# A change to a kernel

A Trainium2 kernel in raw Bass. Each change is traced through the code before it is run; then its result is given, and at the end why.

## The inputs

From the reference program:

~~~python
kernel_name = 'mk_flamingo_gated_d1_seqx_r4_45ca6b'
~~~

The reference program's inputs, by name, type and shape:

~~~text
x: float32 [4, 512, 512]
ctx_512: float32 [4, 64, 128]
g_xattn: float32 [1]
g_ffn: float32 [1]
L0_xattn_Wq: float32 [2048, 512]
L0_xattn_w_kc_q: float32 [16, 128, 384]
L0_xattn_w_kc_kv: float32 [16, 128, 128]
L0_xattn_W_qr: float32 [16, 384, 64]
L0_xattn_W_kr: float32 [16, 128, 64]
L0_xattn_Wo: float32 [512, 2048]
L0_ffn_wq_gate: int32 [1408, 512]
L0_ffn_s_gate: float32 [1408]
L0_ffn_wq_up: int32 [1408, 512]
L0_ffn_s_up: float32 [1408]
L0_ffn_wq_down: int32 [512, 1408]
L0_ffn_s_down: float32 [512]
~~~

## The kernel

This version passes the check below. Parts that the changes do not touch are left out, as marked.

~~~python
import concourse.bass as bass
from concourse import mybir
from contextlib import ExitStack
FP32 = mybir.dt.float32
FP16 = mybir.dt.float16
INT32 = mybir.dt.int32
ALU = mybir.AluOpType
ACT = mybir.ActivationFunctionType
AX = mybir.AxisListType
RMAX = bass.bass_isa.ReduceOp.max
P = 128
B, S, D = 4, 512, 512
H, L = 16, 64
DK = 128
DC = 128
CQ = 384
R = 64
HID = 1408
DCH = D // P
QCH = CQ // P
JCH = HID // P
TPB = S // P
NT = B * TPB
PAIRS = H // 2
BL = B * L
HL = H * L
EPS = 1e-5
ZERO_POINT = 128.0
X_SCALE = 256.0
P_SCALE = 4096.0
TOP = 32768.0
EXACT = 2048.0
TINY = 1e-30
DOWN_J = (3, 3, 3, 2)
PIECES = 3 * 4
# ... lines 36 to 38 left out
def piece_width(n):
    return HID if n < 8 else DOWN_J[n - 8] * D
def t2_at(h):
    return (h // 4) * 4 + (h % 2) * 2 + (h // 2) % 2
def gated_block(nc, x_d, ctx_d, ctx_swapped_d, cos_d, sin_d, gx_d, gf_d, wq_d, wkcq_d, wkckv_d,
                wqr_d, wkr_d, wo_d, wg_d, wu_d, wd_d, sg_d, su_d, sd_d, out_d):
    ctx = ExitStack()
    with ctx:
        def sb(name, shape, dt):
            return ctx.enter_context(nc.sbuf_tensor(name, shape, dt))
        def sem(name):
            return ctx.enter_context(nc.semaphore(name))
        g_region = sb("g_region", [P, 2 * DCH * B * HL], FP16)
        v_region = sb("v_region", [P, PAIRS * 2 * B * D], FP16)
        x_res = sb("x_res", [P, NT, D], FP32)
        work = sb("work", [P, 8192], FP32)
        ident = sb("ident", [P, P], FP32)
        kvt = sb("kvt", [P, BL], FP32)
        down_row = sb("down_row", [P, D], FP32)
        sg = sb("sg", [P, JCH], FP32)
        su = sb("su", [P, JCH], FP32)
# ... lines 60 to 65 stand in the diff
        ln_bias = sb("ln_bias", [P, NT], FP32)
        newton = sb("newton", [P, 3, TPB], FP32)
        spare = sb("spare", [P, TPB * D], FP32)
        row_max = sb("row_max", [P, 2, H], FP32)
        row_sum = sb("row_sum", [P, 2, H], FP32)
        row_inv = sb("row_inv", [P, 2, H], FP32)
        part_max = sb("part_max", [P, 20], FP32)
# ... lines 73 to 78 stand in the diff
        v_all = v_region[:, :].rearrange("p (q s b n) -> p q s b n", q=PAIRS, s=2, b=B)
        g32 = g_region[:, :].bitcast(FP32)
        at = 0
# ... lines 82 to 87 left out
        wkckv = g32[:, at:at + H * DK]
        at += H * DK
        ctx_t = g32[:, at:at + BL]
# ... lines 91 to 96 stand in the diff
        t2 = work[:, 0:H * BL]
        ex = [work[:, i * HL:(i + 1) * HL] for i in range(2)]
        x2t = work[:, 2048:4096].bitcast(FP16).rearrange("p (s c t) -> p s c t", s=2, c=DCH)
        u_t = work[:, 4096:8192]
        a1t = work[:, 4096:4096 + PAIRS * DK].rearrange("p (q k) -> p q k", q=PAIRS)
        pt = work[:, 4096:6144].bitcast(FP16).rearrange("p (i s q t) -> p i s q t", i=2, s=2, q=PAIRS)
        xn = [work[:, 6144 + i * D:6144 + (i + 1) * D] for i in range(2)]
        xt = work[:, 7168:8192].bitcast(FP16).rearrange("p (i s c t) -> p i s c t", i=2, s=2, c=DCH)
# ... lines 105 to 110 stand in the diff
            return g_region[:, k * B * HL:k * B * HL + HOLE]
        def w_hi(n):
# ... lines 113 to 118 stand in the diff
        widest = HOLE // 2
        h_all = v_region[:, PIECES * widest:PIECES * widest + 2 * JCH * S] \
            .rearrange("p (s j t) -> p s j t", s=2, j=JCH)
        w_tmp = v_region[:, PIECES * widest + 2 * JCH * S:PIECES * widest + 2 * JCH * S + 2 * widest].bitcast(FP32)
        ffn_src = [wg_d[:, c, :] for c in range(DCH)] + [wu_d[:, c, :] for c in range(DCH)]
        ffn_src += [wd_d[:, sum(DOWN_J[:k]) * D:sum(DOWN_J[:k + 1]) * D] for k in range(4)]
        psum = ctx.enter_context(nc.psum_tensor("psum", [P, 4096], FP32))
        def slot(n):
            return psum[:, (n % 4) * 1024:(n % 4 + 1) * 1024]
# ... lines 128 to 130 left out
        out_ps = psum[:, 3072:3584]
        xt_ps = psum[:, 3584:4096]
        def gate_ps(j):
# ... lines 134 to 144 stand in the diff
            return sc[:, i:i + 1]
        w_scale = sc[:, 20:23]
        w_inv = sc[:, 23:26]
# ... lines 148 to 151 left out
        keys_loaded = [sem(f"keys_loaded{g}") for g in range(4)]
        wkckv_loaded = sem("wkckv_loaded")
        wq_loaded = [sem(f"wq_loaded{g}") for g in range(4)]
# ... lines 155 to 161 stand in the diff
        rope_step = sem("rope_step")
        kv_ready = sem("kv_ready")
        kr_filled = sem("kr_filled")
        kr_copied = sem("kr_copied")
        a1_filled = sem("a1_filled")
        a1_copied = sem("a1_copied")
# ... lines 168 to 172 left out
        g_hi_ready = sem("g_hi_ready")
        g_lo_ready = sem("g_lo_ready")
        v_filled = sem("v_filled")
# ... lines 176 to 181 stand in the diff
        g_scales_ready = sem("g_scales_ready")
        v_scales_ready = sem("v_scales_ready")
        ffn_scales_ready = sem("ffn_scales_ready")
        big_ready = sem("big_ready")
        tanh_ready = sem("tanh_ready")
        stats_ready = sem("stats_ready")
        meanvar_ready = sem("meanvar_ready")
        x1_stats_ready = sem("x1_stats_ready")
        x1_meanvar_ready = sem("x1_meanvar_ready")
        ln_step = sem("ln_step")
        ln_ready = sem("ln_ready")
# ... lines 193 to 196 left out
        scores_ready = sem("scores_ready")
        row_max_ready = sem("row_max_ready")
        shifted_ready = sem("shifted_ready")
# ... lines 200 to 208 left out
        piece_maxed = sem("piece_maxed")
        piece_cast = sem("piece_cast")
# ... lines 211 to 213 left out
        xn2_ready = sem("xn2_ready")
        x2t_filled = sem("x2t_filled")
        x2t_hi_ready = sem("x2t_hi_ready")
        x2t_lo_ready = sem("x2t_lo_ready")
        gate_filled = sem("gate_filled")
        up_filled = sem("up_filled")
        silu_ready = sem("silu_ready")
        hidden_ready = sem("hidden_ready")
# ... lines 222 to 225 left out
        out_ready = sem("out_ready")
        SLOT_U = PAIRS // 4
        SLOT_V = SLOT_U + H // 4
# ... lines 229 to 237 stand in the diff
            return x_res[:, bass.ds(t, 1), :].rearrange("p a n -> p (a n)")
        block = ctx.enter_context(nc.Block())
        @block.sync
        def _(sp):
            sp.dma_start(ctx_t, ctx_d).then_inc(ctx_loaded, 16)
            sp.dma_start(ctx_s, ctx_swapped_d).then_inc(ctx_loaded, 16)
            sp.dma_start(cos_t, cos_d).then_inc(ctx_loaded, 16)
            sp.dma_start(sin_t, sin_d).then_inc(ctx_loaded, 16)
            sp.dma_start(wkr, wkr_d).then_inc(wkr_loaded, 16)
            sp.dma_start(wkckv, wkckv_d).then_inc(wkckv_loaded, 16)
            for g in range(4):
                sp.dma_start(wo[:, 4 * g:4 * g + 4], wo_d[:, 4 * g:4 * g + 4]).then_inc(wo_loaded[g], 16)
            sp.dma_start(gx[:, :], gx_d.partition_broadcast(P)).then_inc(params_loaded, 16)
            sp.dma_start(gf[:, :], gf_d.partition_broadcast(P)).then_inc(params_loaded, 16)
            sp.dma_start(sg[:, :], sg_d).then_inc(params_loaded, 16)
            sp.dma_start(su[:, :], su_d).then_inc(params_loaded, 16)
            sp.dma_start(down_row[:, :], sd_d.partition_broadcast(P)).then_inc(params_loaded, 16)
            for g in range(4):
                sp.dma_start(wqr[:, 4 * g:4 * g + 4], wqr_d[:, 4 * g:4 * g + 4]).then_inc(keys_loaded[g], 16)
                sp.dma_start(wkcq[:, 4 * g:4 * g + 4], wkcq_d[:, 4 * g:4 * g + 4]).then_inc(keys_loaded[g], 16)
            for g in range(4):
                sp.dma_start(wq[:, 4 * g:4 * g + 4], wq_d[:, 4 * g:4 * g + 4]).then_inc(wq_loaded[g], 16)
            sp.wait_ge(g_scales_ready, 1)
# ... lines 261 to 272 stand in the diff
                sp.wait_ge(piece_cast, PIECES)
                sp.wait_ge(piece_maxed, PIECES)
# ... lines 275 to 281 stand in the diff
                    sp.dma_start(out_d[:, bass.ds(b * TPB + i, 1), :], o_sb[i].rearrange("p (a n) -> p a n", a=1)) \
                        .then_inc(out_stored[i], 16)
            for i in range(TPB):
                sp.wait_ge(out_stored[i], 16 * (B + 1))
        @block.gpsimd
        def _(pool):
# ... lines 288 to 299 left out
                    .then_inc(probs_ready, 1)
            with pool.Fori(0, B - 1) as g:
                for k in range(TPB):
# ... lines 303 to 309 stand in the diff
                        probabilities((B - 1) * TPB + k, k % 2)
            pool.wait_ge(tensor_max, 6)
            nc.gpsimd.partition_all_reduce(all_max[:, 4:8], tens_max[:, 4:8], P, RMAX).then_inc(max_shared, 1)
            pool.wait_ge(big_ready, 1)
            again = pool.value_load(big[0:1, 0:1], min_val=0, max_val=1)
            with pool.If(again != 0):
                pool.wait_ge(attn_ready, NT)
# ... lines 317 to 326 stand in the diff
                    pool.wait_ge(piece_scaled, n + 1)
                    nc.gpsimd.tensor_tensor(w_lo(n), w_tmp[:, 0:w], w_hi(n), ALU.subtract).then_inc(piece_split, 1)
            with pool.Fori(0, B) as b:
                for i in range(TPB):
                    pool.wait_ge(down_scaled, b * TPB + i + 1)
# ... lines 332 to 350 stand in the diff
            for k in range(4):
                act.wait_ge(t2_filled, k + 1)
                nc.scalar.activation(t2[:, k * 1024:(k + 1) * 1024], slot(SLOT_T2 + k), ACT.Copy) \
                    .then_inc(t2_copied, 1)
            def normalise(dst, t):
                return nc.scalar.activation(dst, x_tile(t), ACT.Identity, scale=ln_scale[:, bass.ds(t, 1)],
                                            bias=ln_bias[:, bass.ds(t, 1)])
            act.wait_ge(g_scales_ready, 1)
            for h in range(H):
                act.wait_ge(g_filled, h + 1)
                nc.scalar.activation(g_all[:, 0, :, :, h * L:(h + 1) * L].rearrange("p c b l -> p (c b) l"),
                                     slot(SLOT_G + h).rearrange("p (m l) -> p m l", l=L),
                                     ACT.Copy, scale=s1("g_up")).then_inc(g_hi_ready, 1)
# ... lines 364 to 369 left out
            def attention_period(i, k, scores, probs):
                if scores:
                    act.wait_ge(xt_filled, i + 2)
                    nc.scalar.activation(xt[:, (k + 1) % 2, 0].rearrange("p c t -> p (c t)"), xt_ps, ACT.Copy) \
                        .then_inc(xt_hi_ready, 1)
                if probs:
                    act.wait_ge(pt_filled, i)
                    nc.scalar.activation(pt[:, (k + 1) % 2, 0].rearrange("p q t -> p (q t)"), pt_ps, ACT.Copy,
                                         scale=P_SCALE).then_inc(pt_hi_ready, 1)
                if scores:
                    act.wait_ge(shifted_ready, i + 1)
                    nc.scalar.activation(ex[k % 2], ex[k % 2], ACT.Exp, scale=s1("exp_scale")) \
                        .then_inc(exp_ready, 1)
                    normalise(xn[k % 2], (i + 2) % NT).then_inc(xn_ready, 1)
            for k in range(TPB):
                if k == 2:
# ... lines 386 to 404 stand in the diff
            with act.Fori(0, B) as b:
                for j in range(JCH):
                    act.wait_ge(gate_filled, b * JCH + j + 1)
                    nc.scalar.activation(sil[j % 2], gate_ps(j), ACT.Silu, scale=sg[:, j:j + 1]) \
                        .then_inc(silu_ready, 1)
                    act.wait_ge(hidden_ready, b * JCH + j + 1)
                    nc.scalar.activation(h_all[:, 0, j, :], hid[j % 2], ACT.Copy).then_inc(h_hi_ready, 1)
                    if j in (1, 3, 5, 7):
                        i = j // 2
                        normalise(xn2[i], (b * TPB + TPB + i) % NT).then_inc(xn2_ready, 1)
                first_parts_of_x2t(b + 1, x2t_ps)
        @block.vector
        def _(dve):
# ... lines 418 to 420 left out
            nc.vector.tensor_tensor(by_batch(kvt[:, :]), by_batch(ctx_t),
                                    cos_t.unsqueeze(1).to_broadcast([P, B, L]), ALU.mult).then_inc(rope_step, 1)
            nc.vector.tensor_tensor(by_batch(ctx_s), by_batch(ctx_s),
                                    sin_t.unsqueeze(1).to_broadcast([P, B, L]), ALU.mult).then_inc(rope_step, 1)
            dve.wait_ge(rope_step, 2)
            nc.vector.tensor_tensor(kvt[:, :], kvt[:, :], ctx_s, ALU.add).then_inc(kv_ready, 1)
            maxed = [0]
            def max_of(src):
                nc.vector.tensor_reduce(part_max[:, maxed[0]:maxed[0] + 1], src, AX.X, ALU.max,
                                        apply_absolute_value=True).then_inc(piece_max, 1)
                maxed[0] += 1
            def max_of_four(k):
                dve.wait_ge(piece_max, maxed[0])
                nc.vector.tensor_reduce(tens_max[:, k:k + 1], part_max[:, 4 * k:4 * k + 4], AX.X, ALU.max) \
                    .then_inc(tensor_max, 1)
            steps = [0]
            def step(instruction):
# ... lines 438 to 496 stand in the diff
                var = meanvar[:, :, 1:2].rearrange("p t a -> p (t a)")
                done = [0]
                def after(instruction):
                    instruction.then_inc(ln_step, 1)
                    done[0] += 1
                    dve.wait_ge(ln_step, call * LN_STEPS + done[0])
                after(nc.vector.tensor_scalar(v, var, EPS, None, ALU.add))
                after(nc.vector.tensor_scalar(y.bitcast(INT32), v.bitcast(INT32), 1, None, ALU.logical_shift_right))
                after(nc.vector.tensor_scalar(y.bitcast(INT32), y.bitcast(INT32), -1.0, float(0x5F3759DF),
                                              ALU.mult, ALU.add))
                for _ in range(NEWTONS):
                    after(nc.vector.tensor_tensor(c, y, y, ALU.mult))
                    after(nc.vector.tensor_tensor(c, c, v, ALU.mult))
                    after(nc.vector.tensor_scalar(c, c, -0.5, 1.5, ALU.mult, ALU.add))
                    after(nc.vector.tensor_tensor(y, y, c, ALU.mult))
                after(nc.vector.tensor_scalar(scale, y, X_SCALE, None, ALU.mult))
                nc.vector.scalar_tensor_tensor(out=bias, in0=mean, scalar=-1.0, in1=scale,
# ... lines 514 to 525 stand in the diff
                    out=g_all[:, 1, :, :, h * L:(h + 1) * L].rearrange("p c b l -> p (c b) l"),
# ... lines 527 to 534 stand in the diff
                m = k % 2
                if scores:
                    dve.wait_ge(scores_ready, i + 1)
                    nc.vector.tensor_reduce(row_max[:, m, :], by_head(scores_ps(k)), AX.X, ALU.max) \
                        .then_inc(row_max_ready, 1)
                    dve.wait_ge(row_max_ready, i + 1)
                    nc.vector.tensor_tensor(by_head(ex[m]), by_head(scores_ps(k)),
                                            row_max[:, m, :].unsqueeze(2).to_broadcast([P, H, L]),
                                            ALU.subtract).then_inc(shifted_ready, 1)
                    dve.wait_ge(xt_hi_ready, i + 2)
                    nc.vector.tensor_tensor(xt[:, (k + 1) % 2, 1].rearrange("p c t -> p (c t)"), xt_ps,
                                            xt[:, (k + 1) % 2, 0].rearrange("p c t -> p (c t)"),
                                            ALU.subtract).then_inc(xt_lo_ready, 1)
                if probs:
                    dve.wait_ge(pt_hi_ready, i)
                    nc.vector.scalar_tensor_tensor(out=pt[:, (k + 1) % 2, 1].rearrange("p q t -> p (q t)"),
                                                   in0=pt_ps, scalar=P_SCALE,
                                                   in1=pt[:, (k + 1) % 2, 0].rearrange("p q t -> p (q t)"),
                                                   op0=ALU.mult, op1=ALU.subtract).then_inc(pt_lo_ready, 1)
                if scores:
                    dve.wait_ge(exp_ready, i + 1)
                    nc.vector.tensor_reduce(row_sum[:, m, :], by_head(ex[m]), AX.X, ALU.add) \
                        .then_inc(row_sum_ready, 1)
                    dve.wait_ge(row_sum_ready, i + 1)
                    nc.vector.reciprocal(row_inv[:, m, :], row_sum[:, m, :]).then_inc(row_inv_ready, 1)
                if attn:
                    dve.wait_ge(attn_ready, i - 1)
                    nc.vector.scalar_tensor_tensor(out=x_tile(i - 2), in0=out_ps, scalar=s1("attn_gain"),
                                                   in1=x_tile(i - 2), op0=ALU.mult, op1=ALU.add) \
# ... lines 564 to 579 stand in the diff
            nc.vector.tensor_tensor(xt[:, 0, 1].rearrange("p c t -> p (c t)"), xt_ps,
                                    xt[:, 0, 0].rearrange("p c t -> p (c t)"), ALU.subtract) \
# ... lines 582 to 590 stand in the diff
                    if k == 1:
                        batch_normalisation(g)
            for k in range(TPB):
# ... lines 594 to 598 left out
            def second_parts_of_x2t(b, ps):
                for i in range(TPB):
                    dve.wait_ge(x2t_hi_ready, b * TPB + i + 1)
                    nc.vector.tensor_tensor(x2t[:, 1, :, i * P:(i + 1) * P],
# ... lines 603 to 609 stand in the diff
                                    apply_absolute_value=True).then_inc(tensor_max, 1)
            dve.wait_ge(piece_maxed, PIECES)
            nc.vector.tensor_reduce(tens_max[:, 4:7], ffn_max[:, :].rearrange("p (m n) -> p m n", m=3),
                                    AX.X, ALU.max).then_inc(tensor_max, 1)
            dve.wait_ge(max_shared, 3)
            step(nc.vector.tensor_scalar(w_big, all_max[:, 4:7], EXACT - ZERO_POINT, None, ALU.is_gt))
            step(nc.vector.tensor_reduce(s1("t0"), w_big, AX.X, ALU.max))
            nc.vector.tensor_copy(big[:, :], s1("t0")).then_inc(big_ready, 1)
# ... lines 618 to 623 left out
            step(nc.vector.tensor_tensor(s1("t0"), w_bound[:, 0:1], w_bound[:, 1:2], ALU.mult))
            step(nc.vector.tensor_tensor(s1("t0"), s1("t0"), all_max[:, 7:8], ALU.mult))
# ... lines 626 to 656 left out
        def _(pe):
            pe.wait_ge(wkr_loaded, 16)
            pe.wait_ge(kv_ready, 1)
            for q in range(PAIRS):
                last = nc.tensor.matmul(psum[:, q * BL:(q + 1) * BL], wkr[:, q * P:(q + 1) * P], kvt[:, :],
                                        start=True, stop=True)
                if q % 4 == 3:
                    last.then_inc(kr_filled, 1)
            pe.wait_ge(wkckv_loaded, 16)
            for h in range(H):
                if h in (8, 12):
                    pe.wait_ge(kr_copied, h // 4 - 1)
                last = nc.tensor.matmul(slot(SLOT_U + h // 4)[:, (h % 4) * BL:(h % 4 + 1) * BL],
                                        wkckv[:, h * DK:(h + 1) * DK], kvt[:, :], start=True, stop=True)
# ... lines 671 to 689 stand in the diff
                for c in range(QCH):
                    for h in (2 * q, 2 * q + 1):
                        half = (h % 2) * R
                        last = nc.tensor.matmul(slot(SLOT_A1)[half:half + R, q * DK:(q + 1) * DK],
                                                wqr[:, h, c, :], wkcq[:, h, c, :],
                                                start=c == 0, stop=c == QCH - 1)
                if q % 4 == 3:
                    last.then_inc(a1_filled, 1)
# ... lines 698 to 705 stand in the diff
                                        krt[half:half + R, h // 2, :], start=True, stop=True)
                if h % 4 == 3:
                    last.then_inc(t2_filled, 1)
            for h in range(H):
                if h % 4 == 0:
                    pe.wait_ge(wq_loaded[h // 4], 16)
# ... lines 712 to 715 left out
                for c in range(DCH):
                    last = nc.tensor.matmul(slot(SLOT_G + h)[:, c * BL:(c + 1) * BL], wq[:, h, c * P:(c + 1) * P],
                                            t2[:, t2_at(h) * BL:(t2_at(h) + 1) * BL], start=True, stop=True)
                last.then_inc(g_filled, 1)
            def transpose_rows(dst, src):
                for c in range(DCH):
                    last = nc.tensor.transpose(dst[:, c * P:(c + 1) * P], src[:, c * P:(c + 1) * P], ident[:, :])
# ... lines 723 to 727 left out
            def attention_period(i, k, b, scores, probs, attn):
                if scores:
                    pe.wait_ge(xt_lo_ready, i + 1)
                    if not isinstance(i, int) or i >= 2:
                        pe.wait_ge(shifted_ready, i - 1)
                    m = k % 2
                    for c in range(DCH):
                        for sx, sy in ((0, 0), (0, 1), (1, 0)):
                            for n in range(HL // 512):
                                last = nc.tensor.matmul(scores_ps(k)[:, n * 512:(n + 1) * 512], xt[:, m, sx, c, :],
                                                        g_at(sy, c, b, n), start=c == 0 and sx + sy == 0,
                                                        stop=c == DCH - 1 and sx == 1)
                    last.then_inc(scores_ready, 1)
                    pe.wait_ge(xn_ready, i + 2)
                    transpose_rows(xt_ps, xn[(k + 1) % 2]).then_inc(xt_filled, 1)
                if probs:
                    pe.wait_ge(probs_ready, i)
                    if not isinstance(i, int) or i >= 2:
                        pe.wait_ge(pt_lo_ready, i - 1)
                    for q in range(PAIRS):
                        last = nc.tensor.transpose(pt_ps[:, q * P:(q + 1) * P],
                                                   ex[(k + 1) % 2][:, q * P:(q + 1) * P], ident[:, :])
                    last.then_inc(pt_filled, 1)
                if attn:
                    pe.wait_ge(pt_lo_ready, i - 1)
                    if not isinstance(i, int) or i >= 3:
                        pe.wait_ge(x1_ready, i - 2)
                    bb = b if k % TPB >= 2 else b - 1
                    for q in range(PAIRS):
                        for sx, sy in ((0, 0), (0, 1), (1, 0)):
                            last = nc.tensor.matmul(out_ps, pt[:, k % 2, sx, q, :], v_at(q, sy, bb),
                                                    start=q == 0 and sx + sy == 0,
                                                    stop=q == PAIRS - 1 and sx == 1)
                    last.then_inc(attn_ready, 1)
            pe.wait_ge(ident_ready, 1)
            pe.wait_ge(xn_ready, 1)
            pe.wait_ge(g_lo_ready, H - 3)
            transpose_rows(xt_ps, xn[0]).then_inc(xt_filled, 1)
            pe.wait_ge(g_lo_ready, H)
            for k in range(TPB):
                attention_period(k, k, 0, True, k >= 1, k >= 2)
            with pe.Fori(1, B) as g:
                for k in range(TPB):
                    attention_period(g * TPB + k, k, g, True, True, True)
# ... lines 772 to 781 stand in the diff
                    pe.wait_ge(x2t_lo_ready, b * TPB + TPB)
                    for j in range(JCH):
                        for first, ps, filled, freed in ((0, gate_ps(j), gate_filled, silu_ready),
                                                         (DCH, up_ps(j), up_filled, hidden_ready)):
                            if j >= 2:
                                pe.wait_ge(freed, b * JCH + j - 1)
                            for c in range(DCH):
                                for sx, w in parts:
                                    last = nc.tensor.matmul(ps, w(first + c)[:, j * P:(j + 1) * P], x2t[:, sx, c, :],
# ... lines 791 to 796 stand in the diff
                        if i >= 2:
                            pe.wait_ge(down_scaled, b * TPB + i - 1)
                        for j in range(JCH):
                            n, m = down_piece(j)
                            if i == 0 and j == JCH - 1:
                                pe.wait_ge(h_lo_ready, b * JCH + JCH)
                            for sx, w in parts:
                                last = nc.tensor.matmul(down_ps(i), h_all[:, sx, j, i * P:(i + 1) * P],
                                                        w(8 + n)[:, m * D:(m + 1) * D],
# ... lines 806 to 816 stand in the diff
            pe.wait_ge(big_ready, 1)
            general = pe.value_load(big[0:1, 0:1], min_val=0, max_val=1)
            with pe.If(general != 0):
                pe.wait_ge(piece_split, PIECES)
# ... lines 821 to 871 left out
~~~

## The check

Each version is built for the chip and then run in the instruction-level simulator with its race detector on. The run must end, and the outputs must be finite and agree with the reference within bounds. A version can fail by a data race, a semaphore race, a deadlock, NaN or inf, wrong values, a read of memory that it has not written, or a refusal by the build. The simulator fills memory that was never written with NaN and refuses most reads of bytes that still belong to an earlier tile.

## Change 1, to the kernel above

~~~diff
--- before.py
+++ after.py
@@ -60,6 +60,8 @@
         sgsu = sb("sgsu", [P, JCH], FP32)
         gx = sb("gx", [P, 1], FP32)
         gf = sb("gf", [P, 1], FP32)
+        x_stats = sb("x_stats", [P, TPB, 6], FP32)
+        x_meanvar = sb("x_meanvar", [P, TPB, 2], FP32)
         stats = sb("stats", [P, TPB, 6], FP32)
         meanvar = sb("meanvar", [P, TPB, 2], FP32)
         ln_scale = sb("ln_scale", [P, NT], FP32)
@@ -73,6 +75,7 @@
         tens_max = sb("tens_max", [P, 8], FP32)
         all_max = sb("all_max", [P, 8], FP32)
         ffn_max = sb("ffn_max", [P, PIECES], FP32)
+        part_sum = sb("part_sum", [P, 8], FP32)
         sc = sb("sc", [P, 32], FP32)
         big = sb("big", [P, 1], INT32)
         g_all = g_region[:, :].rearrange("p (s c b n) -> p s c b n", s=2, c=DCH, b=B)
@@ -91,6 +94,7 @@
         ctx_s = g32[:, at + BL:at + 2 * BL]
         cos_t = g32[:, at + 2 * BL:at + 2 * BL + L]
         sin_t = g32[:, at + 2 * BL + L:at + 2 * BL + 2 * L]
+        at_end = at + 2 * BL + 2 * L
         v32 = v_region[:, :].bitcast(FP32)
         wq = x_res
         wo = v32[:, H * D:2 * H * D].rearrange("p (h n) -> p h n", h=H)
@@ -105,6 +109,7 @@
         sil = [work[:, 4096 + i * S:4096 + (i + 1) * S] for i in range(2)]
         hid = [work[:, 5120 + i * S:5120 + (i + 1) * S] for i in range(2)]
         o_sb = [work[:, 6144 + i * D:6144 + (i + 1) * D] for i in range(TPB)]
+        junk = g_region[:, 2 * at_end:2 * at_end + 4 * D]
         krt = spare[:, :].rearrange("p (q n) -> p q n", q=PAIRS)
         xn2 = [spare[:, i * D:(i + 1) * D] for i in range(TPB)]
         def hole(k):
@@ -113,6 +118,9 @@
             w = piece_width(n)
             return hole(n // 2)[:, (n % 2) * (HOLE // 2):(n % 2) * (HOLE // 2) + w]
         def staged(n):
+            room = (work[:, 2048:4096], hole(6), hole(7))[n % 3]
+            return room.bitcast(INT32)[:, 0:piece_width(n)]
+        def staged_again(n):
             return hole(6 + n % 2).bitcast(INT32)[:, 0:piece_width(n)]
         def w_lo(n):
             return v_region[:, n * (HOLE // 2):n * (HOLE // 2) + piece_width(n)]
@@ -134,11 +142,13 @@
             return psum[:, (j % 2) * 512:(j % 2) * 512 + S]
         def up_ps(j):
             return psum[:, 1024 + (j % 2) * 512:1024 + (j % 2) * 512 + S]
+        def bank(i):
+            return psum[:, i * 512:(i + 1) * 512]
         def x2t_ps(i):
-            return psum[:, 2048 + (i % 2) * 512:2048 + (i % 2) * 512 + D]
+            return bank((4, 5, (JCH - 2) % 2, 2 + (JCH - 2) % 2)[i])
         def down_ps(i):
             return psum[:, 3072 + (i % 2) * 512:3072 + (i % 2) * 512 + D]
-        names = ["g_bound", "g_up", "exp_scale", "v_bound", "v_up", "v_down", "tanh_x", "tanh_f",
+        names = ["g_up", "exp_scale", "v_up", "v_down", "tanh_x", "tanh_f",
                  "attn_gain", "t0", "t1", "h_bound", "h_up", "gate_k", "up_k", "down_k"]
         def s1(name):
             i = names.index(name)
@@ -155,7 +165,7 @@
         wo_loaded = [sem(f"wo_loaded{g}") for g in range(4)]
         x_loaded = [sem(f"x_loaded{g}") for g in range(4)]
         params_loaded = sem("params_loaded")
-        piece_loaded = [sem(f"piece_loaded{k}") for k in range(2)]
+        piece_loaded = [sem(f"piece_loaded{k}") for k in range(3)]
         out_stored = [sem(f"out_stored{k}") for k in range(TPB)]
         ident_zeroed = sem("ident_zeroed")
         ident_ready = sem("ident_ready")
@@ -176,6 +186,7 @@
         v_hi_ready = sem("v_hi_ready")
         v_lo_ready = sem("v_lo_ready")
         piece_max = sem("piece_max")
+        squares_ready = sem("squares_ready")
         tensor_max = sem("tensor_max")
         max_shared = sem("max_shared")
         sc_step = sem("sc_step")
@@ -229,9 +240,8 @@
         SLOT_A1 = SLOT_V + 2 * PAIRS
         SLOT_T2 = SLOT_A1 + 1
         SLOT_G = SLOT_T2 + H // 4
-        def v_slots(q):
-            n = (SLOT_V + 2 * q) % 4
-            return psum[:, n * 1024:(n + 2) * 1024]
+        def v_part(s, v):
+            return v_all[:, v // 2, s, v % 2 * 2:v % 2 * 2 + 2].rearrange("p b n -> p (b n)")
         def by_head(a):
             return a.rearrange("p (h l) -> p h l", h=H)
         def x_tile(t):
@@ -261,12 +271,13 @@
             for g in range(B):
                 sp.wait_ge(g_filled, 4 * g + 4)
                 sp.dma_start(x_res[:, TPB * g:TPB * g + TPB], x_d[:, TPB * g:TPB * g + TPB]).then_inc(x_loaded[g], 16)
-            sp.wait_ge(scores_ready, 3 * TPB)
             for n in range(PIECES):
-                if n >= 2:
-                    sp.wait_ge(piece_cast, n - 1)
-                    sp.wait_ge(piece_maxed, n - 1)
-                sp.dma_start(staged(n), ffn_src[n]).then_inc(piece_loaded[n % 2], 16)
+                if n == 1:
+                    sp.wait_ge(scores_ready, 3 * TPB)
+                if n >= 3:
+                    sp.wait_ge(piece_cast, n - 2)
+                    sp.wait_ge(piece_maxed, n - 2)
+                sp.dma_start(staged(n), ffn_src[n]).then_inc(piece_loaded[n % 3], 16)
             sp.wait_ge(big_ready, 1)
             again = sp.value_load(big[0:1, 0:1], min_val=0, max_val=1)
             with sp.If(again != 0):
@@ -275,7 +286,7 @@
                 for n in range(PIECES):
                     if n >= 2:
                         sp.wait_ge(piece_split, n - 1)
-                    sp.dma_start(staged(n), ffn_src[n]).then_inc(piece_loaded[n % 2], 16)
+                    sp.dma_start(staged_again(n), ffn_src[n]).then_inc(piece_loaded[n % 2], 16)
             with sp.Fori(0, B) as b:
                 for i in range(TPB):
                     sp.wait_ge(out_ready, b * TPB + i + 1)
@@ -303,7 +314,7 @@
                     probabilities(g * TPB + k, k % 2)
             for k in range(TPB):
                 for n in range(3 * k, 3 * k + 3):
-                    pool.wait_ge(piece_loaded[n % 2], 16 * (n // 2 + 1))
+                    pool.wait_ge(piece_loaded[n % 3], 16 * (n // 3 + 1))
                     nc.gpsimd.tensor_scalar(w_hi(n), staged(n), -ZERO_POINT, 1.0, ALU.add, ALU.mult) \
                         .then_inc(piece_cast, 1)
                     if n % 3 == 0:
@@ -317,10 +328,10 @@
                 pool.wait_ge(piece_cast, PIECES)
                 for n in range(PIECES):
                     w, k = piece_width(n), n // 4
-                    pool.wait_ge(piece_loaded[n % 2], 16 * (PIECES // 2 + n // 2 + 1))
+                    pool.wait_ge(piece_loaded[n % 2], 16 * (PIECES // 3 + n // 2 + 1))
                     if n:
                         pool.wait_ge(piece_split, n)
-                    nc.gpsimd.tensor_scalar(w_tmp[:, 0:w], staged(n), -ZERO_POINT, w_scale[:, k:k + 1],
+                    nc.gpsimd.tensor_scalar(w_tmp[:, 0:w], staged_again(n), -ZERO_POINT, w_scale[:, k:k + 1],
                                             ALU.add, ALU.mult).then_inc(tmp_ready, 1)
                     pool.wait_ge(tmp_ready, n + 1)
                     nc.gpsimd.tensor_copy(w_hi(n), w_tmp[:, 0:w]).then_inc(piece_scaled, 1)
@@ -332,19 +343,32 @@
                     nc.gpsimd.tensor_tensor(o_sb[i], o_sb[i], x_tile(b * TPB + i), ALU.add).then_inc(out_ready, 1)
         @block.scalar
         def _(act):
+            squared = [0]
+            def squares_of(w, loaded, g):
+                act.wait_ge(loaded[g], 16)
+                if squared[0] > 0:
+                    act.wait_ge(squares_ready, squared[0])
+                nc.scalar.activation(junk[:, :], w[:, 4 * g:4 * g + 4, :].rearrange("p h n -> p (h n)"), ACT.Square,
+                                     accum_out=part_sum[:, squared[0]:squared[0] + 1]).then_inc(squares_ready, 1)
+                squared[0] += 1
             for k in range(2):
                 act.wait_ge(kr_filled, k + 1)
                 nc.scalar.activation(krt[:, 4 * k:4 * k + 4, :].rearrange("p q n -> p (q n)"), slot(k),
                                      ACT.Copy).then_inc(kr_copied, 1)
             for k in range(4):
+                if k < 3:
+                    squares_of(wo, wo_loaded, k)
                 act.wait_ge(u_filled, k + 1)
                 nc.scalar.activation(u_t[:, k * 1024:(k + 1) * 1024], slot(SLOT_U + k), ACT.Copy) \
                     .then_inc(u_copied, 1)
+            squares_of(wo, wo_loaded, 3)
             act.wait_ge(v_scales_ready, 1)
-            for q in range(PAIRS):
-                act.wait_ge(v_filled, q + 1)
-                nc.scalar.activation(v_all[:, q, 0].rearrange("p b n -> p (b n)"), v_slots(q),
-                                     ACT.Copy, scale=s1("v_up")).then_inc(v_hi_ready, 1)
+            for v in range(2 * PAIRS):
+                act.wait_ge(v_filled, v + 1)
+                nc.scalar.activation(v_part(0, v), slot(SLOT_V + v), ACT.Copy, scale=s1("v_up")) \
+                    .then_inc(v_hi_ready, 1)
+                if v >= 12:
+                    squares_of(wq, wq_loaded, v - 12)
             act.wait_ge(params_loaded, 80)
             nc.scalar.activation(s1("tanh_x"), gx[:, :], ACT.Tanh).then_inc(tanh_ready, 1)
             nc.scalar.activation(s1("tanh_f"), gf[:, :], ACT.Tanh).then_inc(tanh_ready, 1)
@@ -386,19 +410,22 @@
                     act.wait_ge(ln_ready, 2)
                 attention_period(k, k, True, k >= 1)
             act.wait_ge(ln_ready, B)
-            with act.Fori(1, B) as g:
+            with act.Fori(1, B - 1) as g:
                 for k in range(TPB):
                     attention_period(g * TPB + k, k, True, True)
+            act.wait_ge(ln_ready, B + 1)
+            for k in range(TPB):
+                attention_period((B - 1) * TPB + k, k, True, True)
+                normalise(xn2[k], k).then_inc(xn2_ready, 1)
             def first_parts_of_x2t(b, ps):
                 for i in range(TPB):
                     act.wait_ge(x2t_filled, b * TPB + i + 1)
                     nc.scalar.activation(x2t[:, 0, :, i * P:(i + 1) * P],
                                          ps(i).rearrange("p (c t) -> p c t", c=DCH), ACT.Copy) \
                         .then_inc(x2t_hi_ready, 1)
-            act.wait_ge(ln_ready, B + 1)
-            for i in range(TPB):
-                normalise(xn2[i], i).then_inc(xn2_ready, 1)
-            first_parts_of_x2t(0, gate_ps)
+            act.wait_ge(piece_cast, PIECES - 2)
+            act.wait_ge(piece_maxed, PIECES - 2)
+            first_parts_of_x2t(0, bank)
             attention_period(NT, 0, False, True)
             act.wait_ge(ffn_scales_ready, 1)
             act.wait_ge(ln_ready, 2 * B)
@@ -438,59 +465,52 @@
                 instruction.then_inc(sc_step, 1)
                 steps[0] += 1
                 dve.wait_ge(sc_step, steps[0])
-            def fold_scales(first, bound, up):
-                step(nc.vector.tensor_tensor(s1("t0"), all_max[:, first:first + 1],
-                                             all_max[:, first + 1:first + 2], ALU.mult))
-                step(nc.vector.tensor_scalar(s1(bound), s1("t0"), float(DK), TINY, ALU.mult, ALU.max))
-                step(nc.vector.reciprocal(s1("t1"), s1(bound)))
-                step(nc.vector.tensor_scalar(s1(up), s1("t1"), TOP, None, ALU.mult))
+            def sum_of_four(k, g):
+                dve.wait_ge(squares_ready, 4 * g + 4)
+                nc.vector.tensor_reduce(tens_max[:, k:k + 1], part_sum[:, 4 * g:4 * g + 4], AX.X, ALU.add) \
+                    .then_inc(tensor_max, 1)
+            def fold_scales(first, up):
+                largest, squares = all_max[:, first:first + 1], all_max[:, first + 1:first + 2]
+                t0, t1 = s1("t0"), s1("t1")
+                step(nc.vector.tensor_scalar(t0, largest, largest, float(DK) ** 2, ALU.mult, ALU.mult))
+                step(nc.vector.tensor_scalar(t0, t0, squares, TINY, ALU.mult, ALU.max))
+                step(nc.vector.tensor_scalar(t1.bitcast(INT32), t0.bitcast(INT32), 1, None, ALU.logical_shift_right))
+                step(nc.vector.tensor_scalar(t1.bitcast(INT32), t1.bitcast(INT32), -1.0, float(0x5F3759DF),
+                                             ALU.mult, ALU.add))
+                step(nc.vector.tensor_scalar(s1(up), t1, 0.9 * TOP, None, ALU.mult))
+                step(nc.vector.reciprocal(t1, s1(up)))
             for k in range(4):
                 dve.wait_ge(u_copied, k + 1)
                 max_of(u_t[:, k * 1024:(k + 1) * 1024])
             max_of_four(0)
-            for g in range(4):
-                dve.wait_ge(wo_loaded[g], 16)
-                max_of(wo[:, 4 * g:4 * g + 4, :].rearrange("p h n -> p (h n)"))
-            max_of_four(1)
+            sum_of_four(1, 0)
             dve.wait_ge(max_shared, 1)
-            fold_scales(0, "v_bound", "v_up")
-            nc.vector.tensor_scalar(s1("v_down"), s1("v_bound"), 1.0 / (TOP * P_SCALE), None, ALU.mult) \
+            fold_scales(0, "v_up")
+            nc.vector.tensor_scalar(s1("v_down"), s1("t1"), 1.0 / P_SCALE, None, ALU.mult) \
                 .then_inc(v_scales_ready, 1)
-            def max_of_wq(g):
-                dve.wait_ge(wq_loaded[g], 16)
-                max_of(wq[:, 4 * g:4 * g + 4, :].rearrange("p h n -> p (h n)"))
-            for q in range(PAIRS):
-                dve.wait_ge(v_hi_ready, q + 1)
-                nc.vector.scalar_tensor_tensor(
-                    out=v_all[:, q, 1].rearrange("p b n -> p (b n)"), in0=v_slots(q), scalar=s1("v_up"),
-                    in1=v_all[:, q, 0].rearrange("p b n -> p (b n)"),
-                    op0=ALU.mult, op1=ALU.subtract).then_inc(v_lo_ready, 1)
-                if q >= PAIRS - 2:
-                    max_of_wq(q - PAIRS + 2)
+            for v in range(2 * PAIRS):
+                dve.wait_ge(v_hi_ready, v + 1)
+                nc.vector.scalar_tensor_tensor(out=v_part(1, v), in0=slot(SLOT_V + v), scalar=s1("v_up"),
+                                               in1=v_part(0, v), op0=ALU.mult, op1=ALU.subtract) \
+                    .then_inc(v_lo_ready, 1)
             for k in range(2):
                 dve.wait_ge(a1_filled, k + 1)
                 nc.vector.tensor_copy(a1t[:, 4 * k:4 * k + 4].rearrange("p q k -> p (q k)"),
                                       slot(SLOT_A1)[:, k * 512:(k + 1) * 512]).then_inc(a1_copied, 1)
-            max_of_wq(2)
-            max_of_wq(3)
-            max_of_four(2)
             for k in range(4):
                 dve.wait_ge(t2_copied, k + 1)
                 max_of(t2[:, k * 1024:(k + 1) * 1024])
-            max_of_four(3)
+            max_of_four(2)
+            sum_of_four(3, 1)
             dve.wait_ge(max_shared, 2)
-            fold_scales(2, "g_bound", "g_up")
-            nc.vector.tensor_scalar(s1("exp_scale"), s1("g_bound"), 1.0 / (TOP * X_SCALE), None, ALU.mult) \
+            fold_scales(2, "g_up")
+            nc.vector.tensor_scalar(s1("exp_scale"), s1("t1"), 1.0 / X_SCALE, None, ALU.mult) \
                 .then_inc(g_scales_ready, 1)
             dve.wait_ge(tanh_ready, 2)
             step(nc.vector.tensor_tensor(s1("attn_gain"), s1("tanh_x"), s1("v_down"), ALU.mult))
-            def statistics(i, at):
-                return nc.vector.bn_stats(stats[:, at, :], x_tile(i))
-            def aggregate(at):
-                return nc.vector.bn_aggr(meanvar[:, at, :], stats[:, at, :])
             NEWTONS = 3
             LN_STEPS = 3 + 4 * NEWTONS + 1
-            def normalisation(call, first):
+            def normalisation(call, first, meanvar):
                 v, y, c = (newton[:, m, :] for m in range(3))
                 scale, bias = ln_scale[:, bass.ds(first, TPB)], ln_bias[:, bass.ds(first, TPB)]
                 mean = meanvar[:, :, 0:1].rearrange("p t a -> p (t a)")
@@ -514,12 +534,12 @@
                                                op0=ALU.mult, op1=ALU.mult).then_inc(ln_ready, 1)
             def x_statistics(t):
                 dve.wait_ge(x_loaded[t // TPB], 16)
-                statistics(t, t % TPB).then_inc(stats_ready, 1)
+                nc.vector.bn_stats(x_stats[:, t % TPB, :], x_tile(t)).then_inc(stats_ready, 1)
                 dve.wait_ge(stats_ready, t + 1)
-                aggregate(t % TPB).then_inc(meanvar_ready, 1)
+                nc.vector.bn_aggr(x_meanvar[:, t % TPB, :], x_stats[:, t % TPB, :]).then_inc(meanvar_ready, 1)
                 if t % TPB == TPB - 1:
                     dve.wait_ge(meanvar_ready, t + 1)
-                    normalisation(t // TPB, t - TPB + 1)
+                    normalisation(t // TPB, t - TPB + 1, x_meanvar)
             for h in range(H):
                 dve.wait_ge(g_hi_ready, h + 1)
                 nc.vector.scalar_tensor_tensor(
@@ -527,8 +547,8 @@
                     in0=slot(SLOT_G + h).rearrange("p (m l) -> p m l", l=L), scalar=s1("g_up"),
                     in1=g_all[:, 0, :, :, h * L:(h + 1) * L].rearrange("p c b l -> p (c b) l"),
                     op0=ALU.mult, op1=ALU.subtract).then_inc(g_lo_ready, 1)
-                if h >= H - 2 * TPB:
-                    x_statistics(h - (H - 2 * TPB))
+                if 8 <= h < 8 + TPB:
+                    x_statistics(h - 8)
             def hold():
                 dve.wait_ge(tanh_ready, 2)
             def attention_period(i, k, scores, probs, attn):
@@ -564,16 +584,17 @@
                         .then_inc(x1_ready, 1)
                     hold()
                     dve.wait_ge(x1_ready, i - 1)
-                    statistics(i - 2, (k + 2) % TPB).then_inc(x1_stats_ready, 1)
+                    nc.vector.bn_stats(stats[:, (k + 2) % TPB, :], x_tile(i - 2)).then_inc(x1_stats_ready, 1)
                     hold()
                     dve.wait_ge(x1_stats_ready, i - 1)
-                    aggregate((k + 2) % TPB).then_inc(x1_meanvar_ready, 1)
+                    nc.vector.bn_aggr(meanvar[:, (k + 2) % TPB, :], stats[:, (k + 2) % TPB, :]) \
+                        .then_inc(x1_meanvar_ready, 1)
             def batch_normalisation(g):
                 dve.wait_ge(x1_meanvar_ready, g * TPB)
-                normalisation(B - 1 + g, (g - 1) * TPB)
+                normalisation(B - 1 + g, (g - 1) * TPB, meanvar)
             def maxima_of_pieces(n0, n1):
                 for n in range(n0, n1):
-                    dve.wait_ge(piece_loaded[n % 2], 16 * (n // 2 + 1))
+                    dve.wait_ge(piece_loaded[n % 3], 16 * (n // 3 + 1))
                     nc.vector.tensor_reduce(ffn_max[:, n:n + 1], staged(n), AX.X, ALU.max,
                                             apply_absolute_value=True).then_inc(piece_maxed, 1)
             dve.wait_ge(xt_hi_ready, 1)
@@ -582,9 +603,8 @@
                 .then_inc(xt_lo_ready, 1)
             for k in range(TPB):
                 attention_period(k, k, True, k >= 1, k >= 2)
-                if k < 2:
-                    for t in range(TPB):
-                        x_statistics((2 + k) * TPB + t)
+                for t in range(TPB + 3 * k, TPB + 3 * k + 3):
+                    x_statistics(t)
             with dve.Fori(1, B - 1) as g:
                 for k in range(TPB):
                     attention_period(g * TPB + k, k, True, True, True)
@@ -603,7 +623,7 @@
                                             ps(i).rearrange("p (c t) -> p c t", c=DCH),
                                             x2t[:, 0, :, i * P:(i + 1) * P], ALU.subtract) \
                         .then_inc(x2t_lo_ready, 1)
-            second_parts_of_x2t(0, gate_ps)
+            second_parts_of_x2t(0, bank)
             attention_period(NT, 0, False, True, True)
             step(nc.vector.tensor_tensor(sgsu[:, :], sg[:, :], su[:, :], ALU.mult))
             nc.vector.tensor_reduce(tens_max[:, 7:8], sgsu[:, :], AX.X, ALU.max,
@@ -671,19 +691,21 @@
                 if h % 4 == 3:
                     last.then_inc(u_filled, 1)
             pe.wait_ge(u_copied, 4)
-            for q in range(PAIRS):
-                if q % 2 == 0:
-                    pe.wait_ge(wo_loaded[q // 2], 16)
-                if q >= 2:
-                    pe.wait_ge(v_lo_ready, q - 1)
-                for b in range(B):
+            for v in range(2 * PAIRS):
+                q = v // 2
+                if v % 4 == 0:
+                    pe.wait_ge(wo_loaded[v // 4], 16)
+                if v >= 4:
+                    pe.wait_ge(v_lo_ready, v - 3)
+                for m in range(2):
+                    b = v % 2 * 2 + m
                     for h in (2 * q, 2 * q + 1):
                         half = (h % 2) * L
                         at_u = h * BL + b * L
-                        last = nc.tensor.matmul(v_slots(q)[half:half + L, b * D:(b + 1) * D],
+                        last = nc.tensor.matmul(slot(SLOT_V + v)[half:half + L, m * D:(m + 1) * D],
                                                 u_t[:, at_u:at_u + L], wo[:, h, :], start=True, stop=True)
                 last.then_inc(v_filled, 1)
-            pe.wait_ge(v_lo_ready, PAIRS - 1)
+            pe.wait_ge(v_lo_ready, 2 * PAIRS - 3)
             for q in range(PAIRS):
                 if q % 2 == 0:
                     pe.wait_ge(keys_loaded[q // 2], 32)
@@ -698,8 +720,10 @@
             for h in range(H):
                 if h % 8 == 0:
                     pe.wait_ge(a1_copied, h // 8 + 1)
-                if h == 4:
-                    pe.wait_ge(v_lo_ready, PAIRS)
+                if h % 4 == 0 and h < 12:
+                    pe.wait_ge(v_lo_ready, 2 * PAIRS - 2 + h // 4)
+                elif h == 12:
+                    pe.wait_ge(a1_copied, 2)
                 half = (h % 2) * R
                 at_h = (t2_at(h) % 4) * BL
                 last = nc.tensor.matmul(slot(SLOT_T2 + h // 4)[:, at_h:at_h + BL], a1t[half:half + R, h // 2, :],
@@ -772,10 +796,6 @@
             def transpose_batch(b, ps):
                 for i in range(TPB):
                     pe.wait_ge(xn2_ready, b * TPB + i + 1)
-                    if not isinstance(b, int):
-                        pe.wait_ge(x2t_lo_ready, b * TPB + max(i - 1, 0))
-                    elif i >= 2:
-                        pe.wait_ge(x2t_lo_ready, i - 1)
                     transpose_rows(ps(i), xn2[i]).then_inc(x2t_filled, 1)
             def feed_forward(parts):
                 with pe.Fori(0, B) as b:
@@ -791,6 +811,8 @@
                                                             start=c == 0 and (sx, w) == parts[0],
                                                             stop=c == DCH - 1 and (sx, w) == parts[-1])
                             last.then_inc(filled, 1)
+                    pe.wait_ge(silu_ready, b * JCH + JCH - 1)
+                    pe.wait_ge(hidden_ready, b * JCH + JCH - 1)
                     transpose_batch(b + 1, x2t_ps)
                     pe.wait_ge(h_lo_ready, b * JCH + JCH - 1)
                     for i in range(TPB):
@@ -806,11 +828,10 @@
                                                         start=j == 0 and (sx, w) == parts[0],
                                                         stop=j == JCH - 1 and (sx, w) == parts[-1])
                         last.then_inc(down_filled, 1)
-            pe.wait_ge(shifted_ready, NT - 1)
-            transpose_batch(0, gate_ps)
+            pe.wait_ge(shifted_ready, NT)
+            transpose_batch(0, bank)
             attention_period(NT, 0, B, False, True, True)
             attention_period(NT + 1, 1, B, False, False, True)
-            pe.wait_ge(shifted_ready, NT)
             pe.wait_ge(pt_lo_ready, NT)
             pe.wait_ge(xt_lo_ready, NT + 1)
             pe.wait_ge(piece_cast, PIECES)
~~~

### Trace

1. Hunks in order.
- Hunks 1-2: new SBUF `x_stats`, `x_meanvar`, `part_sum` (8 columns).
- Hunks 3-4: `at_end`, and `junk`, 2048 FP16 columns of `g_region`.
- Hunk 5: `staged` rotates over three rooms; `staged_again` keeps two.
- Hunk 6: `bank(i)`; `x2t_ps` takes banks 4, 5, 1, 3; four names leave `sc`.
- Hunks 7-9: three `piece_loaded`, new `squares_ready`, `v_part`.
- SP: piece 0 is loaded earlier, reuse distance three.
- Pool: modulus three, and a base of `PIECES // 3` in the second pass.
- ACT: `squares_of`, V copied in 16 halves, `xn2` normalised within the last batch.
- DVE: `sum_of_four`, a new `fold_scales`, no maxima of `wo` and `wq`, renumbered `max_of_four`, rescheduled statistics.
- PE: V in 16 slots, new waits before A1, T2 and the x2t transposes.

2. Does `junk` fit and stay private? `g_region` has 2·4·4·1024 = 32768 FP16 columns. `at` before `wkckv` is in left-out lines, so the exact offset is unseen. `squares_of` waits `squares_ready` before each rewrite. The later `g_all` writes follow `g_scales_ready`, which depends on `sum_of_four(3, 1)` and its wait for 8 squares. The rewrite order is closed; the offset stays unseen.

3. Are the squares ordered and legal? ACT does `activation(junk, ..., ACT.Square, accum_out=part_sum[...])` after `act.wait_ge(loaded[g], 16)`. The first four cover `wo`, columns 0..3; `v >= 12` gives `wq` groups 0..3, columns 4..7. `sum_of_four(1, 0)` waits 4 and reads 0:4; `sum_of_four(3, 1)` waits 8 and reads 4:8. Writers precede readers.

4. V slots. `SLOT_U` = 2 and `SLOT_V` = 6, so v = 0 takes slot 2. The U slots are 2, 3, 0, 1, and `u_copied >= 4` guards them. v = 4 reuses slot 2 with `v_lo_ready >= 1`; v = 15 takes slot 1 with `v_lo_ready >= 12`, which covers v = 11. `SLOT_A1` = 22 is slot 2, last held by v = 12, and the wait is 2·8 − 3 = 13. T2 starts at 23: slot 3 (v = 13, wait 14), slot 0 (v = 14, wait 15), slot 1 (v = 15, wait 16), slot 2 (A1, `a1_copied >= 2`). Every count lands exactly.

5. `fold_scales`: t0 = largest²·128²·squares, the shifted-integer guess approximates 1/√t0, `up` = 0.9·TOP times that, and t1 = 1/up. `v_down` = t1/P_SCALE and `exp_scale` = t1/X_SCALE invert the same `up`, so the guess's error cancels. The bound is looser than a true maximum, but the low FP16 part still has room. The [P, 1] scalars are legal per the Trainium skill's Vector engine page. Each step waits on `sc_step`.

6. Where do the remaining maxima live? `max_of` writes `part_max[:, maxed[0]:maxed[0] + 1]` and increments `maxed[0]`. `max_of_four(k)` reads `part_max[:, 4 * k:4 * k + 4]`: its column is fixed by k, not by `maxed`. The diff does not alter either function.
- Before the change: U filled columns 0..3, `wo` 4..7, `wq` 8..11, T2 12..15; calls 0, 1, 2, 3 read those ranges.
- After: U makes `maxed` 0 to 4 and writes columns 0..3. `max_of_four(0)` reads 0:4, correct.
- The `wo` and `wq` calls are deleted, so `maxed` remains 4.
- T2: k = 0 writes column 4, k = 1 column 5, k = 2 column 6, k = 3 column 7; `maxed` becomes 8.
- `max_of_four(2)` waits `piece_max >= 8`, which is met, then reads `part_max[:, 8:12]`.
Who writes columns 8..11? Among printed lines the only writer of `part_max` is `max_of`, called eight times in all. No printed memset touches it. `part_max` is its own `sb` tensor of 20 columns, so no other tensor's view supplies these bytes.

7. What follows? The reduction reads four never-written columns, which hold NaN in the simulator, and writes `tens_max[:, 2:3]`. That feeds `all_max`, then `fold_scales(2, "g_up")`, then `g_up` and `exp_scale`, on which every score rests. The T2 maxima in columns 4..7 are read by nobody. The read occurs on every schedule, because the addresses are fixed when the program is written.

8. Remaining places, briefly.
- Statistics: h = 8..11 gives tiles 0..3, then k = 0..3 gives 4..6, 7..9, 10..12, 13..15. Call 1 finishes at k = 1; ACT waits `ln_ready >= 2` at k == 2. All 16 tiles are covered.
- Staging: piece 0 lands in `work[:, 2048:4096]` after `g_filled` 16, so T2 is dead. Pieces 0, 3, 6, 9 use this room; `piece_cast` and `piece_maxed` at 10 release it for `x2t`. Closed.
- Second pass: each `piece_loaded` counted 4 before, and `PIECES // 3` is 4. Consistent.
- x2t: banks 1 and 3 are last used by j = 9, and the waits of `b * JCH + 10` cover it; j = 10 uses banks 0 and 2. Closed.
- `xn2` in the last batch: `ln_ready >= B + 1` is the call at g = 1, which covers tiles 0..3.

9. Does an earlier fault pre-empt step 6? The DVE reaches `max_of_four(2)` right after T2, before G and the attention. Steps 2 to 5 show no stall or race earlier in the printed lines. `tensor_max` counts still run 1, 2, 3, 4 and then 5, 6, so Pool's waits are met.

10. Forecast: the version should fail. The certain and earliest fault is `max_of_four(2)` reading `part_max[:, 8:12]`, never written since the removed maxima moved T2 to columns 4..7. The read of unwritten memory is the first event; a NaN report is the next likeliest label. Everything else traced appears ordered.

Verdict before the run: it reads memory that it has not written, or goes out of bounds (chance of passing: 3 in 100).

### Result

The version failed with a data race.

~~~text
RaceCondition: Single-core race (core 0)
WRITE(v_region) without proper synchronization with prior op READ(v_region) which is PE instruction #87, but this WRITE is only synchronized with PE instructions through #84.
Prior Instruction I-1963 :  PE Matmult out=[dt.float32@psum_set+1536:[[4096, 64], [1, 512]]] in=[dt.float32@v_region_set+15360:[[16384, 128], [1, 512]], dt.float32@work_set+7872:[[8192, 128], [1, 64]]] start_tensor_calc=True stop_tensor_calc=True tile_size=(128, 64) tile_position=(0, 0) 
Current Instruction I-937 : DVE TensorScalarPtr wait:S[v_hi_ready]>=15 out=[dt.float16@v_region_set+30720:[[32768, 128], [1, 1024]]] in=[dt.float32@psum_set:[[4096, 128], [1, 1024]], dt.float32@sc_set+2:[[32, 128], [1, 1]], dt.float16@v_region_set+28672:[[32768, 128], [1, 1024]]] op0=AluOpType.mult reverse0=False op1=AluOpType.subtract reverse1=False apply_transpose=False is_tensor_scalar_addr=False is_scalar_tensor_tensor=True is_tensor_tensor_scan=False negate_second_output=False  update:S[v_lo_ready]++1
~~~

## Trying a fix

The prior op is a PE read of `v_region` at FP32 column 15360. `wo` starts at 8192, so this is head 14; its output at `psum` column 1536 is slot 1, m = 1, hence v = 15. The current op is the DVE write of `v_part(1, 14)`, FP16 columns 30720 to 31743: the same bytes. Its wait `v_hi_ready` >= 15 proves only `v_filled` >= 15, PE #84. Splitting each pair made v = 15 reread heads 14 and 15 afterwards. Other halves overwrite heads already consumed. The DVE must wait for `v_filled` 16 there; a wait on the ACT would needlessly hold the high half, whose head 12 is finished. Step 6's separate `part_max[:, 8:12]` slip is mended too: read the last four columns.

~~~diff
--- before.py
+++ after.py
@@ -459,5 +459,5 @@
             def max_of_four(k):
                 dve.wait_ge(piece_max, maxed[0])
-                nc.vector.tensor_reduce(tens_max[:, k:k + 1], part_max[:, 4 * k:4 * k + 4], AX.X, ALU.max) \
+                nc.vector.tensor_reduce(tens_max[:, k:k + 1], part_max[:, maxed[0] - 4:maxed[0]], AX.X, ALU.max) \
                     .then_inc(tensor_max, 1)
             steps = [0]
@@ -491,4 +491,6 @@
             for v in range(2 * PAIRS):
                 dve.wait_ge(v_hi_ready, v + 1)
+                if v == 2 * PAIRS - 2:
+                    dve.wait_ge(v_filled, 2 * PAIRS)
                 nc.vector.scalar_tensor_tensor(out=v_part(1, v), in0=slot(SLOT_V + v), scalar=s1("v_up"),
                                                in1=v_part(0, v), op0=ALU.mult, op1=ALU.subtract) \
~~~

With `v_filled` at 16, every matmul on `wo` has finished before head 14 is overwritten. PE's v = 15 needs only `v_lo_ready` 12, so the new wait cannot deadlock. `max_of_four` now reads columns 0 to 3 and then 4 to 7, all written and covered by `piece_max`. The remaining risk is a later fault that the race hid, in the `junk` offset or another left-out line; the printed counts argue against one. Chance of passing: 84 in 100.

The patched version passed the check.

The pass confirms that the two hunks suffice together; neither was tested alone, and the patched version was not run on a chip. The patch cures the race: the wait for `v_filled` 16 is needed order. It gives up only the overlap of the DVE's low part of v = 14 with PE's v = 15 matmuls. The same wait on ACT, before its copy of v = 14, would also do, through `v_hi_ready`.

## Why change 1 failed

The rule, from code and message: a wait that leads back to v's own fill does not cover the reads by v + 1 of the same `wo` head. In the passing kernel a pair had one fill, so `v_hi_ready` at `q + 1` covered all four batches before the low part was written. On a chip the engines are ordered only by semaphores, so `wo` could be overwritten before PE reads it; no chip run shows how often.

The rule for step 6's fault, from the code: a reader's column range must be the one that the writer's running index has filled by then. Before the change each call of `max_of_four(k)` came after exactly 4·(k + 1) calls of `max_of`, which kept `4 * k` and `maxed[0]` in step.

The trace in hindsight. Step 4 checked `slot(SLOT_V + v)` in PSUM and stopped there. It never asked where `v_part(0, v)` and `v_part(1, v)` land in SBUF, although the printed `wo` view, `v_all` and the matmul operand `wo[:, h, :]` are enough to do so. Step 9 then claimed no earlier race from steps that had not looked. Step 1 also miscounted, without effect on the verdict: two names leave `names`, `g_bound` and `v_bound`, not four.

Step 6 found a second fault that stands by the code. It comes later on the DVE than the race, so no run showed its effect; the patched version mends it too. The error was ranking it first: step 10 calls it the earliest fault and the first event, and the race comes before it.

To carry over. When one fill signal is split into parts and the output overwrites an input in the same region, map each output part to input offsets and check that its wait covers every part that reads those bytes, as well as the PSUM slots.
